# The instruction placed ahead of the GpSimd row gathers in the expert and combine stages

A Trainium2 kernel in raw Bass, reviewed for correctness before it was run.

## The reference

~~~python
import numpy as np
import jax
import jax.numpy as jnp
def _softmax(x, axis=-1):
    return jax.nn.softmax(x, axis=axis)
def _gelu(x):
    return jax.nn.gelu(x, approximate=True)
def _silu(x):
    return jax.nn.silu(x)
def _sigmoid(x):
    return jax.nn.sigmoid(x)
def _layernorm(x, axis=-1, eps=1e-05):
    m = jnp.mean(x, axis=axis, keepdims=True)
    v = jnp.var(x, axis=axis, keepdims=True)
    return (x - m) / jnp.sqrt(v + eps)
def _scatter_add(tgt, idx, src, axis=0):
    return tgt.at[idx].add(src)
def _segment_sum(src, seg, n):
    return jax.ops.segment_sum(src, seg, n)
kernel_name = 'mk_recurrent_d1_jaxref_r4_51abd4'
def setup_inputs(seed: int=0):
    np.random.seed(seed)
    _w = jnp.asarray
    def _L0_attn_setup():
        import jax, jax.numpy as jnp
        import numpy as np
        H, HKV, HD = (16, 4, 128)
        def _rope(x, cos, sin):
            xr = x.reshape(*x.shape[:-1], HD // 2, 2)
            a, b = (xr[..., 0], xr[..., 1])
            c = cos[None, :, None, :]
            s = sin[None, :, None, :]
            return jnp.stack([a * c - b * s, a * s + b * c], axis=-1).reshape(x.shape)
        key = jax.random.key(seed)
        ks = jax.random.split(key, 5)
        B, T, C = (2, 512, 512)
        std = 0.02
        return {'x': jax.random.normal(ks[0], (B, T, C), jnp.float32), 'Wq': jax.random.normal(ks[1], (C, H * HD), jnp.float32) * std, 'bq': jnp.zeros((H * HD,), jnp.float32), 'Wk': jax.random.normal(ks[2], (C, HKV * HD), jnp.float32) * std, 'bk': jnp.zeros((HKV * HD,), jnp.float32), 'Wv': jax.random.normal(ks[3], (C, HKV * HD), jnp.float32) * std, 'bv': jnp.zeros((HKV * HD,), jnp.float32), 'Wo': jax.random.normal(ks[4], (H * HD, C), jnp.float32) * std, 'bo': jnp.zeros((C,), jnp.float32)}
    _L0_attn_in = _L0_attn_setup()
    def _L0_ffn_setup():
        import jax, jax.numpy as jnp
        import numpy as np
        E = 32
        K = 6
        H = 512
        I = 256
        T = 512
        CAP = 192
        SCALE = 1.5
        SWIGLU_LIMIT = 10.0
        key = jax.random.key(seed)
        ks = jax.random.split(key, 9)
        def s(k, shape, fan):
            return jax.random.normal(k, shape, jnp.float32) * fan ** (-0.5)
        return {'x': jax.random.normal(ks[0], (1, T, H), jnp.float32), 'gate_w': s(ks[1], (E, H), H), 'bias': jax.random.normal(ks[2], (E,), jnp.float32) * 0.01, 'w_gate': s(ks[3], (E, I, H), H), 'w_up': s(ks[4], (E, I, H), H), 'w_down': s(ks[5], (E, H, I), I), 'sg': s(ks[6], (I, H), H), 'su': s(ks[7], (I, H), H), 'sd': s(ks[8], (H, I), I)}
    _L0_ffn_in = _L0_ffn_setup()
    _d = {'L0_attn_x': _L0_attn_in['x'], 'L0_attn_Wq': _L0_attn_in['Wq'], 'L0_attn_bq': _L0_attn_in['bq'], 'L0_attn_Wk': _L0_attn_in['Wk'], 'L0_attn_bk': _L0_attn_in['bk'], 'L0_attn_Wv': _L0_attn_in['Wv'], 'L0_attn_bv': _L0_attn_in['bv'], 'L0_attn_Wo': _L0_attn_in['Wo'], 'L0_attn_bo': _L0_attn_in['bo'], 'L0_ffn_gate_w': _L0_ffn_in['gate_w'], 'L0_ffn_bias': _L0_ffn_in['bias'], 'L0_ffn_w_gate': _L0_ffn_in['w_gate'], 'L0_ffn_w_up': _L0_ffn_in['w_up'], 'L0_ffn_w_down': _L0_ffn_in['w_down'], 'L0_ffn_sg': _L0_ffn_in['sg'], 'L0_ffn_su': _L0_ffn_in['su'], 'L0_ffn_sd': _L0_ffn_in['sd']}
    _x0 = _d['L0_attn_x']
    _d['L0_attn_x'] = jax.random.normal(jax.random.fold_in(jax.random.key(seed), 1), (1, 2048, 512), dtype=_x0.dtype)
    del _x0
    return _d
def reference(L0_attn_x, L0_attn_Wq, L0_attn_bq, L0_attn_Wk, L0_attn_bk, L0_attn_Wv, L0_attn_bv, L0_attn_Wo, L0_attn_bo, L0_ffn_gate_w, L0_ffn_bias, L0_ffn_w_gate, L0_ffn_w_up, L0_ffn_w_down, L0_ffn_sg, L0_ffn_su, L0_ffn_sd):
    def _L0_attn_ref(x, Wq, bq, Wk, bk, Wv, bv, Wo, bo):
        import jax, jax.numpy as jnp
        import numpy as np
        H, HKV, HD = (16, 4, 128)
        def _rope(x, cos, sin):
            xr = x.reshape(*x.shape[:-1], HD // 2, 2)
            a, b = (xr[..., 0], xr[..., 1])
            c = cos[None, :, None, :]
            s = sin[None, :, None, :]
            return jnp.stack([a * c - b * s, a * s + b * c], axis=-1).reshape(x.shape)
        B, T, C = x.shape
        G = H // HKV
        q = (x @ Wq + bq).reshape(B, T, H, HD)
        k = (x @ Wk + bk).reshape(B, T, HKV, HD)
        v = (x @ Wv + bv).reshape(B, T, HKV, HD)
        theta = 1.0 / 10000.0 ** (jnp.arange(0, HD, 2, dtype=jnp.float32) / HD)
        freqs = jnp.arange(T, dtype=jnp.float32)[:, None] * theta[None, :]
        cos, sin = (jnp.cos(freqs), jnp.sin(freqs))
        q = _rope(q, cos, sin)
        k = _rope(k, cos, sin)
        q = q.transpose(0, 2, 1, 3).reshape(B, G, HKV, T, HD)
        k = k.transpose(0, 2, 1, 3)
        v = v.transpose(0, 2, 1, 3)
        scale = 1.0 / np.sqrt(H).astype(np.float32)
        scores = jnp.einsum('bgjtd,bjsd->bgjts', q, k) * scale
        mask = jnp.tril(jnp.ones((T, T), dtype=bool))
        scores = jnp.where(mask[None, None, None], scores, -jnp.inf)
        wei = jax.nn.softmax(scores, axis=-1)
        out = jnp.einsum('bgjts,bjsd->bgjtd', wei, v)
        out = out.transpose(0, 3, 1, 2, 4).reshape(B, T, H * HD)
        return out @ Wo + bo
    def _L0_ffn_ref(x, gate_w, bias, w_gate, w_up, w_down, sg, su, sd):
        import jax, jax.numpy as jnp
        import numpy as np
        E = 32
        K = 6
        H = 512
        I = 256
        T = 512
        CAP = 192
        SCALE = 1.5
        SWIGLU_LIMIT = 10.0
        B, S, Hd = x.shape
        h = x.reshape(-1, Hd)
        logits = h @ gate_w.T
        scores = jnp.sqrt(jax.nn.softplus(logits))
        _, topk_idx = jax.lax.top_k(scores + bias[None, :], K)
        topk_w = jnp.take_along_axis(scores, topk_idx, axis=1)
        topk_w = topk_w / jnp.sum(topk_w, axis=-1, keepdims=True)
        topk_w = topk_w * SCALE
        eid = topk_idx.reshape(-1)
        onehot = jax.nn.one_hot(eid, E, dtype=jnp.int32)
        pos = jnp.cumsum(onehot, axis=0) - 1
        pos = jnp.take_along_axis(pos, eid[:, None], axis=1)[:, 0]
        valid = pos < CAP
        pos = jnp.where(valid, pos, CAP)
        h_rep = jnp.repeat(h, K, axis=0)
        xb = jnp.zeros((E, CAP + 1, Hd), x.dtype).at[eid, pos].set(h_rep)
        g = jnp.einsum('ech,eih->eci', xb, w_gate)
        u = jnp.einsum('ech,eih->eci', xb, w_up)
        inter = jax.nn.silu(g) * u
        yb = jnp.einsum('eci,ehi->ech', inter, w_down)
        w_slot = jnp.where(valid, topk_w.reshape(-1), 0.0)
        y = yb[eid, pos] * w_slot[:, None]
        routed = y.reshape(-1, K, Hd).sum(axis=1)
        si = jax.nn.silu(h @ sg.T) * (h @ su.T)
        si = jnp.clip(si, -SWIGLU_LIMIT, SWIGLU_LIMIT)
        shared = si @ sd.T
        return (routed + shared).reshape(B, S, Hd)
    x = L0_attn_x
    xn = _layernorm(x, axis=-1)
    s = _L0_attn_ref(xn, L0_attn_Wq, L0_attn_bq, L0_attn_Wk, L0_attn_bk, L0_attn_Wv, L0_attn_bv, L0_attn_Wo, L0_attn_bo)
    g = _silu(_L0_ffn_ref(xn, L0_ffn_gate_w, L0_ffn_bias, L0_ffn_w_gate, L0_ffn_w_up, L0_ffn_w_down, L0_ffn_sg, L0_ffn_su, L0_ffn_sd))
    x = x + s * g
    return x
_drawn_inputs = setup_inputs
def setup_inputs(seed=0):
    import zlib
    import numpy as np
    out = dict(_drawn_inputs(seed))
    spreads = {'L0_attn_bq': (0.0, 0.8),
     'L0_attn_bk': (0.0, 0.8),
     'L0_attn_bv': (0.0, 0.1),
     'L0_attn_bo': (0.0, 0.1)}
    factors = {'L0_attn_Wq': 8.0,
     'L0_attn_Wk': 8.0,
     'L0_attn_Wv': 4.703,
     'L0_ffn_gate_w': 3.037,
     'L0_ffn_bias': 8.0,
     'L0_ffn_w_gate': 2.903,
     'L0_ffn_w_up': 2.718,
     'L0_ffn_w_down': 2.733}
    for name, (base, spread) in spreads.items():
        noise = np.random.default_rng([zlib.crc32(name.encode()), seed]).standard_normal(out[name].shape)
        drawn = base * np.exp(spread * noise) if base else spread * noise
        out[name] = jnp.asarray(drawn.astype(out[name].dtype))
    for name, factor in factors.items():
        out[name] = (out[name] * factor).astype(out[name].dtype)
    return out
~~~

## The kernel before

This version passed the check below.

Parts that the change does not touch are left out, as marked.

~~~python
from contextlib import ExitStack
import numpy as np
import concourse.bass as bass
from concourse import mybir
F32 = mybir.dt.float32
F32R = mybir.dt.float32r
BF16 = mybir.dt.bfloat16
U32 = mybir.dt.uint32
ACT = mybir.ActivationFunctionType
ALU = mybir.AluOpType
AX = mybir.AxisListType
P = 128
T, C = 2048, 512
HEADS, KV, HD = 16, 4, 128
G = HEADS // KV
E, K, CAP = 32, 6, 192
I = 256
NT, NC = T // P, C // P
TG, NG = 512, T // 512
NI = I // P
HALF = CAP // 2
ROUTE_SCALE = 1.5
CLIP = 10.0
EPS = 1e-5
FAR = float(1 << 20)
QSCALE = HEADS ** -0.5
ROPED = HEADS + KV
C_ID, C_MASK, C_UPPER, C_ONES, C_ITEM, C_BASE = 0, 128, 256, 384, 512, 544
C_END = 576
# ... lines 30 to 48 left out
def project(nc, ins, d, keep):
    with ExitStack() as ctx:
        sb = lambda n, s, dt=F32: ctx.enter_context(nc.sbuf_tensor(n, s, dt))
        sem = lambda n: ctx.enter_context(nc.semaphore(n))
# ... lines 53 to 89 left out
        p_t = ctx.enter_context(nc.psum_tensor("p_t", [P, 2, 512], F32))
        p_p = ctx.enter_context(nc.psum_tensor("p_p", [P, 4, 512], F32))
        p_v = ctx.enter_context(nc.psum_tensor("p_v", [P, 2, 512], F32))
        ident = cst[:, C_ID:C_ID + P]
        p_logit = p_p[:, 2, :].rearrange("p (n e) -> p n e", e=E)
        p_pos = p_t[:, 0, :].rearrange("p (n e) -> p n e", e=E)
# ... lines 96 to 117 left out
        PAIRS = ROPED // 2
# ... lines 119 to 121 left out
        def _(sp):
# ... lines 123 to 139 left out
            for u in range(NG):
                sp.sem_inc(rot_stored[u], 16)
            def store(n):
                for u in range(NG):
# ... lines 144 to 158 left out
            for k in range(4):
                sp.wait_ge(row_stored[k], 16 * 8)
        @block.gpsimd
        def _(pool):
            pool.memset(zero_u[:, :], 0).then_inc(zero_ready, 1)
# ... lines 164 to 173 left out
        def _(act):
            act.dma_start(cst[:, :], ins["cst"]).then_inc(const_loaded, 16)
            act.dma_start(gw[:, :, :], ins["gate_w"]).then_inc(const_loaded, 16)
            act.dma_start(bv[:, :], ins["bv"]).then_inc(const_loaded, 16)
# ... lines 178 to 209 left out
            def head(n, b, count):
                for u in range(NG):
                    act.wait_ge(qk_psum, 4 * n + u + 1)
                    act.wait_ge(t2_done, 4 * n + u + 3)
                    h = HD // 2
                    nc.scalar.activation(swapped[0:h, u % 2, :], p_p[h:P, u, :], ACT.Identity, bias=w_raw[h:P, b, C:C + 1])
                    nc.scalar.activation(swapped[h:P, u % 2, :], p_p[0:h, u, :], ACT.Identity, bias=w_raw[0:h, b, C:C + 1])\
                      .then_inc(swap_ready, 1)
                    if u == 1 and count is not None:
# ... lines 219 to 243 left out
        def _(dve):
# ... lines 245 to 253 left out
            dve.wait_ge(const_loaded, 64)
            v.tensor_copy(ones_b[:, :], cst[:, C_ONES:C_ONES + P])
            v.tensor_copy(upper_b[:, :], cst[:, C_UPPER:C_UPPER + P])
            v.tensor_copy(one_r[:, :], cst[0:1, C_ONES:C_ONES + P])
            v.tensor_copy(gw_hi[:, :, :], gw[:, :, :])
            link(v.tensor_copy(bv_hi[:, :], bv[:, :]))
            v.tensor_tensor(gw_lo[:, :, :], gw[:, :, :], gw_hi[:, :, :].bitcast(F32), ALU.subtract)
            v.tensor_tensor(bv_lo[:, :], bv[:, :], bv_hi[:, :].bitcast(F32), ALU.subtract)
            for q in range(NG):
# ... lines 263 to 272 left out
                link(v.reciprocal(rstd[:, s], sd[:, s]))
                link(v.tensor_tensor(tmp[:, s], rstd[:, s], rstd[:, s], ALU.mult))
                link(v.tensor_tensor(tmp[:, s], tmp[:, s], var[:, s], ALU.mult))
                link(v.tensor_scalar(tmp[:, s], tmp[:, s], -0.5, 1.5, ALU.mult, ALU.add))
                link(v.tensor_tensor(rstd[:, s], rstd[:, s], tmp[:, s], ALU.mult))
                for t in range(4 * q, 4 * q + 4):
                    v.tensor_scalar(xn[:, t, :], xn[:, t, :], mv[:, t, 0:1], rstd[:, t:t + 1],
                                    ALU.subtract, ALU.mult).then_inc(xn_ready, 1)
            dve.wait_ge(wv_hi_ready, 1)
            v.tensor_tensor(wv_lo[:, :, :], wv[:, :, :], wv_hi[:, :, :].bitcast(F32), ALU.subtract).then_inc(wv_ready, 1)
# ... lines 283 to 289 left out
            link(v.tensor_copy(logit, p_logit))
            v.scalar_tensor_tensor(ra, logit, -1.0, logit, ALU.mult, ALU.min).then_inc(na_ready, 1)
            dve.wait_ge(exp_ready, 1)
            publish(v.tensor_scalar(rc, rb, 1.0, None, ALU.add), lnin_ready)
            link(v.scalar_tensor_tensor(ra, rc, -1.0, rb, ALU.add, ALU.subtract))
            link(v.reciprocal(hot(0), rc))
            link(v.scalar_tensor_tensor(ra, ra, -1.0, hot(0), ALU.mult, ALU.mult))
            link(v.scalar_tensor_tensor(ra, logit, 0.0, ra, ALU.max, ALU.add))
            dve.wait_ge(ln_ready, 1)
            v.scalar_tensor_tensor(rb, hot(1), 2e-35, ra, ALU.max, ALU.add).then_inc(sp_ready, 1)
            dve.wait_ge(sqrt_ready, 1)
            link(v.reciprocal(rc, ra))
            link(v.tensor_tensor(rc, rc, rb, ALU.mult))
            link(v.tensor_tensor(ra, ra, rc, ALU.add))
            link(v.tensor_scalar(ra, ra, 0.5, None, ALU.mult))
            score = ra
            link(v.tensor_tensor(rb, score, ebias[:, :].unsqueeze(1).to_broadcast([P, NT, E]), ALU.add))
# ... lines 307 to 312 left out
            link(v.tensor_copy(topf[:, :, :], topi[:, :, :]))
            item = cst[:, C_ITEM:C_ITEM + E].unsqueeze(1).to_broadcast([P, NT, E])
            for k in range(K):
                last = v.tensor_tensor(hot(k), item, topf[:, :, k:k + 1].to_broadcast([P, NT, E]), ALU.is_equal)
# ... lines 317 to 326 left out
            for k in range(K):
                link(v.tensor_tensor(rc, hot(k), score, ALU.mult))
                link(v.tensor_reduce(wk[:, k, :], rc, AX.X, ALU.add))
            dve.wait_ge(pos_ready, 1)
            link(v.tensor_scalar(rb, p_pos, float(CAP), FAR, ALU.is_ge, ALU.mult))
            link(v.tensor_tensor(rb, p_pos, rb, ALU.add))
            link(v.tensor_tensor(rb, rb, cst[:, C_BASE:C_BASE + E].unsqueeze(1).to_broadcast([P, NT, E]), ALU.add))
            for k in range(K):
                link(v.tensor_tensor(rc, hot(k), rb, ALU.mult))
                link(v.tensor_reduce(dk[:, k, :], rc, AX.X, ALU.add))
            v.tensor_copy(scat[:, :, :], dk[:, :, :]).then_inc(route_ready, 1)
# ... lines 338 to 342 left out
            link(v.tensor_scalar(held, dk[:, :, :], FAR, None, ALU.is_lt))
            link(v.tensor_tensor(wk[:, :, :], wk[:, :, :], held, ALU.mult))
            for k in range(K):
                v.scalar_tensor_tensor(keep["weight"][:, k, :], wk[:, k, :], ROUTE_SCALE, wrec[:, :], ALU.mult, ALU.mult)
            link(v.tensor_tensor(dk[:, :, :], dk[:, :, :], held, ALU.mult))
            link(v.tensor_copy(keep["slot"][:, :, :], dk[:, :, :]))
            def weight_lo(b, count):
                dve.wait_ge(w_hi_ready, count)
                v.tensor_tensor(w_lo[:, b, :], w_raw[:, b, 0:C], w_hi[:, b, :].bitcast(F32), ALU.subtract).then_inc(w_ready, 1)
            def rotate(n, u, scale):
                dve.wait_ge(t2_done, 4 * n + u + 5)
                v.scalar_tensor_tensor(t1[:, u, :], t1[:, u, :], scale, t2[:, u, :],
                                       ALU.mult, ALU.add).then_inc(rot_ready, 1)
            def head(n, b, scale, more):
                for u in range(NG):
# ... lines 358 to 360 left out
                    v.scalar_tensor_tensor(t1[:, u, :], p_p[:, u, :], w_raw[:, b, C:C + 1], rope[:, 0, cols],
                                           ALU.add, ALU.mult)
                    v.scalar_tensor_tensor(t2[:, u, :], swapped[:, u % 2, :], scale, rope[:, 1, cols],
                                           ALU.mult, ALU.mult).then_inc(t2_done, 1)
                    if u:
                        rotate(n, u - 1, scale)
# ... lines 367 to 369 left out
            dve.wait_ge(rope_loaded, 16)
            dve.sem_inc(t2_done, 4)
            weight_lo(0, 1)
            with dve.Fori(0, HEADS // 2) as i:
# ... lines 374 to 383 left out
            for g in range(NG):
                for i in range(NI):
                    dve.wait_ge(silu_ready, NI * g + i + 1)
                    link(v.tensor_tensor(t1[:, i, :], t1[:, i, :], p_p[:, 2 + i, :], ALU.mult))
                    link(v.tensor_scalar(t1[:, i, :], t1[:, i, :], CLIP, -CLIP, ALU.min, ALU.max))
                    if g:
# ... lines 390 to 462 left out
def attend(nc, ins, d, keep):
    UNITS = [4 * (r + 1) for r in range(NG)]
    BEFORE = [sum(UNITS[:r]) for r in range(NG)]
    HU = sum(UNITS)
    JU = G * HU
    JT = JU + G * NG
    SRING, TRING, PRING, NRING = 5, 2, 4, 8
    LAG = 2
    TAIL = 5
    with ExitStack() as ctx:
        sb = lambda n, s, dt=F32: ctx.enter_context(nc.sbuf_tensor(n, s, dt))
        ps = lambda n, s: ctx.enter_context(nc.psum_tensor(n, s, F32))
        sem = lambda n: ctx.enter_context(nc.semaphore(n))
# ... lines 476 to 487 left out
        ident_b, mask_b = sb("ident_b", [P, P], BF16), sb("mask_b", [P, P], BF16)
        cst = keep["cst"]
        ident, ones = cst[:, C_ID:C_ID + P], cst[:, C_ONES:C_ONES + P]
        p_s, p_t, p_o = ps("p_s", [P, SRING, 512]), ps("p_tr", [P, TRING, 512]), ps("p_o", [P, 512])
        const_ready = sem("const_ready")
# ... lines 493 to 502 left out
        SCORE_CREDIT, PV_CREDIT = HU, 16
        block = ctx.enter_context(nc.Block())
        groups = [(g, r) for g in range(G) for r in range(NG)]
        def rows(g, r):
            return [(i, 16 * g + 4 * r + i, r + 1) for i in range(4)]
        def chunk_index(g, r, i, c):
# ... lines 509 to 539 left out
        def _(sp):
# ... lines 541 to 558 left out
            for b in range(2):
                sp.sem_inc(out_stored[b], 16)
            with sp.Fori(0, KV) as j:
                for r in range(NG):
# ... lines 563 to 567 left out
            for b in range(2):
                sp.wait_ge(out_stored[b], 16 + 16 * KV * len(groups) // 2)
        @block.gpsimd
        def _(pool):
            def split(hi, lo, raw, done, count):
                blocks = lambda m: m.rearrange("p (a b) -> p a b", b=P) if len(m.shape) == 2 else m
                nc.gpsimd.tensor_tensor(blocks(hi), blocks(raw), ones.unsqueeze(1).to_broadcast([P, TG // P, P]),
                                        ALU.mult).then_inc(split_hi, 1)
                pool.wait_ge(split_hi, count)
                nc.gpsimd.tensor_tensor(lo, raw, hi.bitcast(F32), ALU.subtract).then_inc(done, 1)
            for s in (q_split, k_split, v_split):
                pool.sem_inc(s, 4)
            with pool.Fori(0, KV) as j:
                at = [0]
# ... lines 582 to 599 left out
        def _(act):
            act.sem_inc(exp_done, SRING)
            with act.Fori(0, KV) as j:
                ahead = []
# ... lines 604 to 606 left out
                def exp(g, r, i, c):
# ... lines 608 to 610 left out
                    nc.scalar.activation(prob[:, r % 2, i, c * TG:c * TG + w], p_s[:, m % SRING, 0:w], ACT.Exp,
                                         bias=neg_max[:, row % NRING:row % NRING + 1],
                                         accum_out=chunk_sum[:, r % 2, i, c:c + 1]).then_inc(exp_done, 1)
                def chunk(g, r, i, c):
# ... lines 615 to 643 left out
        def _(dve):
            v = nc.vector
            v.tensor_copy(mask_b[:, :], cst[:, C_MASK:C_MASK + P]).then_inc(const_ready, 1)
            v.tensor_copy(ident_b[:, :], ident).then_inc(const_ready, 1)
            dve.sem_inc(out_ready, 2)
            with dve.Fori(0, KV) as j:
                def chunk(g, r, i, c):
# ... lines 651 to 675 left out
                def out(g, r, _):
# ... lines 677 to 679 left out
                    dve.wait_ge(out_stored[n % 2], 16 * (8 * j + n // 2) + 16)
                    v.tensor_tensor(head_out[:, n % 2, :], p_o[:, :], inv_cols[:, n % 2, :], ALU.mult).then_inc(out_ready, 1)
                do = {"chunk": chunk, "unit": unit, "sums": lambda *_: None, "out": out}
                for what, *at in opening():
# ... lines 684 to 688 left out
        def _(pe):
            pe.wait_ge(const_ready, 2)
            pe.sem_inc(scores_ready, SCORE_CREDIT)
            pe.sem_inc(pv_done, PV_CREDIT)
            with pe.Fori(0, KV) as j:
                waiting = []
# ... lines 695 to 722 left out
                        return pt_ready, JU * j + unit_index(g, r, k) + 1
                    return cols_ready, 16 * j + 4 * g + r + 1
                def unit(g, r, k):
                    b = bank_index(g, r, k)
                    if b >= TRING:
                        pe.wait_ge(*bank_free(b))
                    for i in range(first_row(r, k), 4):
                        if k == 0:
                            pe.wait_ge(exp_done, JU * j + chunk_index(g, r, i, r) + 1 + SRING)
                        last = nc.tensor.transpose(p_t[:, b % TRING, i * P:(i + 1) * P], prob[:, r % 2, i, k * P:(k + 1) * P], ident)
                    last.then_inc(bank_filled, 1)
                    waiting.append((g, r, k))
                    if len(waiting) > LAG:
                        multiply(*waiting.pop(0))
                def sums(g, r, _):
                    b = bank_index(g, r, UNITS[r])
                    pe.wait_ge(inv_ready, 16 * j + 4 * g + r + 1)
                    pe.wait_ge(*bank_free(b))
                    for i in range(4):
                        last = nc.tensor.transpose(p_t[:, b % TRING, i * P:(i + 1) * P],
                                                   inv_sum[:, r % 2, i:i + 1].to_broadcast([P, P]), ident)
                    last.then_inc(bank_filled, 1)
                do = {"chunk": chunk, "unit": unit, "sums": sums, "out": lambda *_: None}
                for what, *at in opening():
                    do[what](*at)
                for n in range(len(groups)):
                    for what, *at in plan(n):
                        do[what](*at)
                while waiting:
                    multiply(*waiting.pop(0))
def experts(nc, ins, d, keep):
    with ExitStack() as ctx:
        sb = lambda n, s, dt=F32: ctx.enter_context(nc.sbuf_tensor(n, s, dt))
        ps = lambda n, s: ctx.enter_context(nc.psum_tensor(n, s, F32))
        sem = lambda n: ctx.enter_context(nc.semaphore(n))
        both = lambda n: [sem(f"{n}{b}") for b in range(2)]
        index = sb("index", [HALF, 2, 2], U32)
        rows = sb("rows", [HALF, 2, 2, C])
        gu_raw, dn_raw = sb("gu_raw", [P, 2, NC, 2 * I]), sb("dn_raw", [P, 2, NI, C])
        gu_hi, gu_lo = sb("gu_hi", [P, 2, NC, 2 * I], F32R), sb("gu_lo", [P, 2, NC, 2 * I], F32R)
        dn_hi, dn_lo = sb("dn_hi", [P, 2, NI, C], F32R), sb("dn_lo", [P, 2, NI, C], F32R)
        et_hi, et_lo = sb("et_hi", [P, 2, 2, 2 * CAP], F32R), sb("et_lo", [P, 2, 2, 2 * CAP], F32R)
        silu, inner = sb("silu", [P, 2, NI * CAP]), sb("inner", [P, 2, NI * CAP])
        in_hi, in_lo = sb("in_hi", [P, 2, NI, CAP], F32R), sb("in_lo", [P, 2, NI, CAP], F32R)
        rows_out = sb("rows_out", [HALF, 2, 2, C])
        wo_raw = sb("wo_raw", [P, 1, C])
        wo_hi, wo_lo = keep["wo_hi"], keep["wo_lo"]
        ident = keep["cst"][0:HALF, C_ID:C_ID + HALF]
        ones = keep["cst"][:, C_ONES:C_ONES + P]
        p_x, p_gu, p_y = ps("p_x", [P, 2, 512]), ps("p_gu", [P, 2, 2, 512]), ps("p_y", [P, 2, 512])
        index_loaded, gathered, w_loaded, stored = (both(n) for n in ("index_loaded", "gathered", "ew_loaded", "stored"))
        wo_loaded, wo_hi_ready, wo_ready = sem("wo_loaded"), sem("wo_hi_ready"), sem("wo_ready")
        gu_hi_ready, gu_ready = sem("gu_hi_ready"), sem("gu_ready")
        dn_hi_ready, dn_ready = sem("dn_hi_ready"), sem("dn_ready")
        x_psum, et_hi_ready, et_ready = sem("x_psum"), sem("et_hi_ready"), sem("et_ready")
        gu_done, silu_ready, inner_ready, in_hi_ready, in_ready = (
            sem(n) for n in ("gu_done", "esilu_ready", "inner_ready", "in_hi_ready", "in_ready"))
        y_done, y_evicted, given = sem("y_done"), sem("y_evicted"), sem("given")
        block = ctx.enter_context(nc.Block())
        PAIRS = E // 2 - 1
        CR = 2
        @block.sync
        def _(sp):
            def load(e, b):
                if not isinstance(e, int):
                    sp.wait_ge(gathered[b], 16 * (e - b))
                for h in range(2):
                    sp.dma_start(index[:, b, h:h + 1], d["slot_token"][bass.ds(e * CAP + h * HALF, HALF), :])\
                      .then_inc(index_loaded[b], 16)
                sp.wait_ge(gu_ready, e + 1)
                sp.dma_start(gu_raw[:, b, :, :], ins["wgu"][bass.ds(e, 1)].rearrange("e p c n -> p (e c) n")).then_inc(w_loaded[b], 16)
                sp.wait_ge(dn_ready, e + 1)
                sp.dma_start(dn_raw[:, b, :, :], ins["wdn"][bass.ds(e, 1)].rearrange("e p c n -> p (e c) n")).then_inc(w_loaded[b], 16)
            load(0, 0)
            load(1, 1)
            sp.dma_start(wo_raw[:, :, :], ins["wo"][:, PAIRS:PAIRS + 1, :]).then_inc(wo_loaded, 16)
            with sp.Fori(0, PAIRS) as i:
                sp.wait_ge(wo_ready, i + 1)
                sp.dma_start(wo_raw[:, :, :], ins["wo"][:, bass.ds(i, 1), :]).then_inc(wo_loaded, 16)
                for b in range(2):
                    load(2 * i + b + 2, b)
            for b in range(2):
                sp.wait_ge(stored[b], 16 * (E // 2) + 16)
        @block.gpsimd
        def _(pool):
            def gather(e, b):
                pool.wait_ge(x_psum, e + 1)
                pool.wait_ge(index_loaded[b], 16 * (e - b) + 32)
                pool.wait_ge(given, 1)
                for h in range(2):
                    pool.indirect_dma_start(rows[:, b, h, :], None, d["xn"],
                                            bass.IndirectOffsetOnAxis(ap=index[:, b, h:h + 1], axis=0),
                                            bounds_check=T - 1, oob_is_err=False).then_inc(gathered[b], 16)
            def split_down(e, b):
                pool.wait_ge(w_loaded[b], 16 * (e - b) + 32)
                pool.wait_ge(y_done, e + 1)
                blocks = lambda m: m.rearrange("p a (u v) -> p (a u) v", v=P)
                nc.gpsimd.tensor_tensor(blocks(dn_hi[:, b, :, :]), blocks(dn_raw[:, b, :, :]),
                                        ones.unsqueeze(1).to_broadcast([P, NI * C // P, P]), ALU.mult).then_inc(dn_hi_ready, 1)
                pool.wait_ge(dn_hi_ready, e + 1)
                nc.gpsimd.tensor_tensor(dn_lo[:, b, :, :], dn_raw[:, b, :, :], dn_hi[:, b, :, :].bitcast(F32),
                                        ALU.subtract).then_inc(dn_ready, 1)
            pool.sem_inc(dn_ready, CR)
            pool.sem_inc(given, 1)
            gather(0, 0)
            gather(1, 1)
            with pool.Fori(0, PAIRS) as i:
                for b in range(2):
                    split_down(2 * i + b, b)
                    gather(2 * i + b + 2, b)
            split_down(E - 2, 0)
            split_down(E - 1, 1)
        @block.scalar
        def _(act):
            def weights(e, b):
                act.wait_ge(w_loaded[b], 16 * (e - b) + 32)
                act.wait_ge(gu_done, e + 1)
                nc.scalar.activation(gu_hi[:, b, :, :], gu_raw[:, b, :, :], ACT.Copy).then_inc(gu_hi_ready, 1)
            def tokens(e, b):
                act.wait_ge(x_psum, e + 1 + CR)
                nc.scalar.activation(et_hi[:, b, :, :], p_x[:, :, 0:2 * CAP], ACT.Copy).then_inc(et_hi_ready, 1)
            def gate(e, b):
                act.wait_ge(gu_done, e + 1 + CR)
                nc.scalar.activation(silu[:, b, :], p_gu[:, b, 0, 0:NI * CAP], ACT.Silu).then_inc(silu_ready, 1)
            def evict(e, b):
                act.wait_ge(y_done, e + 1 + CR)
                act.wait_ge(stored[b], 8 * (e - b) + 16)
                nc.scalar.activation(rows_out[:, b, :, :], p_y[0:HALF, :, :], ACT.Copy).then_inc(y_evicted, 1)
            def store(e, b):
                act.wait_ge(y_evicted, e + 1 + 1)
                act.dma_start(d["expert"].rearrange("(e h p) c -> e p h c", h=2, p=HALF)[bass.ds(e, 1)]
                              .rearrange("e p h c -> p (e h) c"), rows_out[:, b, :, :]).then_inc(stored[b], 16)
            def project_weights(h, count):
                act.wait_ge(wo_loaded, 16 * count)
                nc.scalar.activation(wo_hi[:, bass.ds(h, 1), :], wo_raw[:, :, :], ACT.Copy).then_inc(wo_hi_ready, 1)
            for b in range(2):
                act.sem_inc(stored[b], 16)
            act.sem_inc(y_evicted, 1)
            weights(0, 0)
            tokens(0, 0)
# ... lines 863 to 882 left out
        def _(dve):
# ... lines 884 to 892 left out
            def gate(e, b):
                dve.wait_ge(silu_ready, e + 1)
                v.tensor_tensor(inner[:, b, :], silu[:, b, :], p_gu[:, b, 1, 0:NI * CAP], ALU.mult).then_inc(inner_ready, 1)
                dve.wait_ge(inner_ready, e + 1)
                dve.wait_ge(y_done, e + 1)
                flat = lambda m: m[:, b, :, :].rearrange("p i n -> p (i n)")
                v.tensor_copy(flat(in_hi), inner[:, b, :]).then_inc(in_hi_ready, 1)
                dve.wait_ge(in_hi_ready, e + 1)
                v.tensor_tensor(flat(in_lo), inner[:, b, :], flat(in_hi).bitcast(F32), ALU.subtract).then_inc(in_ready, 1)
            def project_weights(h, count):
                dve.wait_ge(wo_hi_ready, count)
                v.tensor_tensor(wo_lo[:, bass.ds(h, 1), :], wo_raw[:, :, :],
                                wo_hi[:, bass.ds(h, 1), :].bitcast(F32), ALU.subtract).then_inc(wo_ready, 1)
            dve.sem_inc(gu_ready, CR)
            weights(0, 0)
            tokens(0, 0)
# ... lines 909 to 923 left out
        def _(pe):
            def tokens(e, b):
# ... lines 926 to 930 left out
                for c in range(NC):
                    for h in range(2):
                        x = (c % 2) * CAP + h * HALF
                        last = nc.tensor.transpose(p_x[:, c // 2, x:x + HALF], rows[:, b, h, c * P:(c + 1) * P], ident)
                last.then_inc(x_psum, 1)
            def gate_up(e, b):
# ... lines 937 to 946 left out
            def down(e, b):
                pe.wait_ge(dn_ready, e + 1 + CR)
                pe.wait_ge(in_ready, e + 1 + CR)
                pe.wait_ge(y_evicted, e + 1)
                for h in range(2):
                    for i in range(NI):
                        a = slice(h * HALF, (h + 1) * HALF)
                        last = three_passes(nc, p_y[0:HALF, h, :], in_hi[:, b, i, a], in_lo[:, b, i, a],
                                            dn_hi[:, b, i, :], dn_lo[:, b, i, :], i == 0, i == NI - 1)
                last.then_inc(y_done, 1)
            pe.sem_inc(x_psum, CR)
            pe.sem_inc(gu_done, CR)
            pe.sem_inc(y_done, CR)
            pe.sem_inc(in_ready, CR)
            tokens(0, 0)
            gate_up(0, 0)
            tokens(1, 1)
            with pe.Fori(0, PAIRS) as i:
                for b in (1, 0):
                    e = 2 * i + 2 - b
                    gate_up(e, b)
                    down(e - 1, 1 - b)
                    tokens(e + 1, 1 - b)
            gate_up(E - 1, 1)
            down(E - 2, 0)
            down(E - 1, 1)
def combine(nc, ins, d, keep, out):
    with ExitStack() as ctx:
        sb = lambda n, s, dt=F32: ctx.enter_context(nc.sbuf_tensor(n, s, dt))
        sem = lambda n: ctx.enter_context(nc.semaphore(n))
        both = lambda n: [sem(f"{n}{b}") for b in range(2)]
        o_raw = sb("o_raw", [P, 2, HEADS, P])
        o_hi, o_lo = sb("o_hi", [P, 2, HEADS, P], F32R), sb("o_lo", [P, 2, HEADS, P], F32R)
        chosen = sb("chosen", [P, 2, K, C])
        shared, x = sb("shared", [P, 2, C]), sb("x_in", [P, 2, C])
        mixed, gate, result = sb("mixed", [P, 2, C]), sb("gate", [P, 2, C]), sb("result", [P, 2, C])
        bias = sb("bias", [P, C])
        slot = sb("slot_now", [P, 2, K], U32)
        wo_hi, wo_lo = keep["wo_hi"], keep["wo_lo"]
        p_s = ctx.enter_context(nc.psum_tensor("p_proj", [P, 2, 512], F32))
        o_loaded, row_loaded, chosen_loaded, written = (both(n) for n in ("o_loaded", "row_loaded", "chosen_loaded", "written"))
        bias_loaded, slot_ready = sem("bias_loaded"), sem("slot_ready")
        o_hi_ready, o_ready, s_done = sem("o_hi_ready"), sem("o_ready"), sem("s_done")
        mix_chain, gate_ready, end_chain, result_ready = sem("mix_chain"), sem("gate_ready"), sem("end_chain"), sem("result_ready")
        given = sem("given2")
        block = ctx.enter_context(nc.Block())
        CR = 2
        @block.sync
        def _(sp):
            def load(t, b):
                sp.wait_ge(o_ready, t + 1)
                sp.dma_start(o_raw[:, b, :, :], d["o"].rearrange("h p n -> p h n")[:, :, bass.ds(t * P, P)]).then_inc(o_loaded[b], 16)
                sp.wait_ge(result_ready, t + 1)
                sp.dma_start(shared[:, b, :], d["shared"][bass.ds(t * P, P), :]).then_inc(row_loaded[b], 16)
                sp.dma_start(x[:, b, :], ins["x"][bass.ds(t * P, P), :]).then_inc(row_loaded[b], 16)
            def store(t, b):
                sp.wait_ge(result_ready, t + 1 + CR)
                sp.dma_start(out[bass.ds(t * P, P), :], result[:, b, :]).then_inc(written[b], 16)
            sp.dma_start(bias[:, :], ins["bo"][0].partition_broadcast(P)).then_inc(bias_loaded, 16)
            load(0, 0)
            load(1, 1)
            with sp.Fori(0, NT // 2 - 1) as i:
                for b in range(2):
                    store(2 * i + b, b)
                    load(2 * i + b + 2, b)
            for b in range(2):
                store(NT - 2 + b, b)
            for b in range(2):
                sp.wait_ge(written[b], 8 * NT + 16)
        @block.gpsimd
        def _(pool):
            with pool.Fori(0, NT // 2) as i:
                for b in range(2):
                    pool.wait_ge(slot_ready, 2 * i + b + 1)
                    pool.wait_ge(given, 1)
                    for k in range(K):
                        pool.indirect_dma_start(chosen[:, b, k, :], None, d["expert"],
                                                bass.IndirectOffsetOnAxis(ap=slot[:, b, k:k + 1], axis=0),
                                                bounds_check=E * CAP - 1, oob_is_err=False).then_inc(chosen_loaded[b], 16)
        @block.scalar
        def _(act):
            def tile(t, b):
                act.wait_ge(o_loaded[b], 8 * (t - b) + 16)
                act.wait_ge(s_done, t + 1)
                nc.scalar.activation(o_hi[:, b, :, :], o_raw[:, b, :, :], ACT.Copy).then_inc(o_hi_ready, 1)
            def gates(t, b):
                act.wait_ge(mix_chain, K * t + K)
                nc.scalar.activation(gate[:, b, :], mixed[:, b, :], ACT.Silu).then_inc(gate_ready, 1)
            act.sem_inc(given, 1)
            for b in range(2):
                act.sem_inc(written[b], 16)
            with act.Fori(0, NT // 2) as i:
                for b in range(2):
                    tile(2 * i + b, b)
                    gates(2 * i + b, b)
        @block.vector
        def _(dve):
            v = nc.vector
            def tile(t, b, ahead):
                dve.wait_ge(o_hi_ready, t + 1)
                v.tensor_tensor(o_lo[:, b, :, :], o_raw[:, b, :, :], o_hi[:, b, :, :].bitcast(F32), ALU.subtract).then_inc(o_ready, 1)
                dve.wait_ge(row_loaded[b], 16 * (t - b) + 32)
                dve.wait_ge(chosen_loaded[b], 8 * K * (t - b) + 16 * K)
                for k in range(K):
                    if k:
                        dve.wait_ge(mix_chain, K * t + k)
                    v.scalar_tensor_tensor(mixed[:, b, :], chosen[:, b, k, :], keep["weight"][:, k, bass.ds(t, 1)],
                                           mixed[:, b, :] if k else shared[:, b, :], ALU.mult, ALU.add).then_inc(mix_chain, 1)
                if ahead:
                    next_slots(t + 2, b)
            def next_slots(t, b):
                if not (isinstance(t, int) and t < 2):
                    dve.wait_ge(mix_chain, K * (t - 1))
                v.tensor_copy(slot[:, b, :], keep["slot"][:, :, bass.ds(t, 1)].rearrange("p k t -> p (k t)")).then_inc(slot_ready, 1)
            def finish(t, b):
                dve.wait_ge(s_done, t + 1 + CR)
                dve.wait_ge(written[b], 8 * (t - b) + 16)
                v.tensor_tensor(result[:, b, :], p_s[:, b, :], bias[:, :], ALU.add).then_inc(end_chain, 1)
                dve.wait_ge(end_chain, 2 * t + 1)
                dve.wait_ge(gate_ready, t + 1)
                v.tensor_tensor(result[:, b, :], result[:, b, :], gate[:, b, :], ALU.mult).then_inc(end_chain, 1)
                dve.wait_ge(end_chain, 2 * t + 2)
                v.tensor_tensor(result[:, b, :], result[:, b, :], x[:, b, :], ALU.add).then_inc(result_ready, 1)
            dve.sem_inc(o_ready, CR)
            dve.sem_inc(result_ready, CR)
            dve.wait_ge(bias_loaded, 16)
            next_slots(0, 0)
# ... lines 1074 to 1088 left out
        def _(pe):
            pe.sem_inc(s_done, CR)
            with pe.Fori(0, NT // 2) as i:
                for b in range(2):
# ... lines 1093 to 1099 left out
def build(nc, ins, out):
    d = {
        "xn": nc.dram_tensor("xn_rows", (T, C), F32).ap(),
        "qk": nc.dram_tensor("qk_heads", (ROPED, P, T), F32).ap(),
        "v": nc.dram_tensor("v_rows", (T, KV * HD), F32).ap(),
        "o": nc.dram_tensor("o_heads", (HEADS, P, T), F32).ap(),
        "slot_token": nc.dram_tensor("slot_token", (E * CAP, 1), U32).ap(),
        "expert": nc.dram_tensor("expert_rows", (E * CAP, C), F32).ap(),
        "shared": nc.dram_tensor("shared_rows", (T, C), F32).ap(),
    }
    with ExitStack() as ctx:
        sb = lambda n, s, dt=F32: ctx.enter_context(nc.sbuf_tensor(n, s, dt))
        keep = {"cst": sb("cst", [P, C_END]), "slot": sb("slot", [P, K, NT], U32), "weight": sb("weight", [P, K, NT])}
        project(nc, ins, d, keep)
        nc.disable_value_cache = True
        attend(nc, ins, d, keep)
        keep["wo_hi"], keep["wo_lo"] = sb("wo_hi", [P, HEADS, C], F32R), sb("wo_lo", [P, HEADS, C], F32R)
        experts(nc, ins, d, keep)
        combine(nc, ins, d, keep, out)
def lay_out(L0_attn_x, L0_attn_Wq, L0_attn_bq, L0_attn_Wk, L0_attn_bk, L0_attn_Wv, L0_attn_bv, L0_attn_Wo,
            L0_attn_bo, L0_ffn_gate_w, L0_ffn_bias, L0_ffn_w_gate, L0_ffn_w_up, L0_ffn_w_down, L0_ffn_sg,
# ... lines 1121 to 1128 left out
    wqk = np.concatenate([w.reshape(ROPED, NC, P, HD).transpose(0, 2, 1, 3).reshape(ROPED, P, NC * HD),
                          b[:, :, None]], axis=2)
    def rows(m):
        m = np.swapaxes(np.asarray(m), -1, -2)
        m = m.reshape(*m.shape[:-2], m.shape[-2] // P, P, m.shape[-1])
        return np.swapaxes(m, -3, -2)
    return {
        "x": a(np.asarray(L0_attn_x).reshape(T, C)),
        "wqk": a(wqk),
        "wv": a(rows(np.asarray(L0_attn_Wv).T)),
        "bv": a(np.asarray(L0_attn_bv).reshape(1, -1)),
        "wo": a(rows(np.asarray(L0_attn_Wo).T)),
        "bo": a(np.asarray(L0_attn_bo).reshape(1, -1)),
        "gate_w": a(rows(L0_ffn_gate_w)),
        "ebias": a(np.asarray(L0_ffn_bias)),
        "wgu": a(np.concatenate([rows(L0_ffn_w_gate), rows(L0_ffn_w_up)], axis=3)),
        "wdn": a(rows(L0_ffn_w_down)),
        "sgu": a(np.concatenate([rows(L0_ffn_sg), rows(L0_ffn_su)], axis=2)),
        "sdn": a(rows(L0_ffn_sd)),
        "cst": constant_table(),
        "rope": rope_table(),
        "tok": (np.arange(NT, dtype=np.uint32)[None, :] * P + np.arange(P, dtype=np.uint32)[:, None]).astype(np.uint32),
    }
def kernel(**inputs):
# ... lines 1153 to 1156 left out
    ins = {n: nc.dram_tensor(f"in_{n}", v.shape, mybir.dt.from_np(v.dtype), kind="ExternalInput").ap()
           for n, v in arrays.items()}
    out = nc.dram_tensor("out", (T, C), F32, kind="ExternalOutput").ap()
# ... lines 1160 to 1163 left out
~~~

## The change

Both stages fetch rows with indirect DMAs from the GpSimd queue, and each group of gathers used to sit behind a wait on a semaphore (`given`, `given2`) raised once at the start of the stage. The change drops these two semaphores. In their place a helper, `turn`, issues one tiny GpSimd multiply into a private one-element tile. The real waits on indices and free buffers then come before an ordinary engine instruction, and the gathers follow it in the same queue.

~~~diff
--- before.py
+++ after.py
@@ -749,16 +749,18 @@
                     for what, *at in plan(n):
                         do[what](*at)
                 while waiting:
                     multiply(*waiting.pop(0))
+def turn(nc, tick, source):
+    nc.gpsimd.tensor_tensor(tick[:, :], source[0:1, 0:1], source[0:1, 0:1], ALU.mult)
 def experts(nc, ins, d, keep):
     with ExitStack() as ctx:
         sb = lambda n, s, dt=F32: ctx.enter_context(nc.sbuf_tensor(n, s, dt))
         ps = lambda n, s: ctx.enter_context(nc.psum_tensor(n, s, F32))
         sem = lambda n: ctx.enter_context(nc.semaphore(n))
         both = lambda n: [sem(f"{n}{b}") for b in range(2)]
         index = sb("index", [HALF, 2, 2], U32)
-        rows = sb("rows", [HALF, 2, 2, C])
+        rows, tick = sb("rows", [HALF, 2, 2, C]), sb("tick", [1, 1])
         gu_raw, dn_raw = sb("gu_raw", [P, 2, NC, 2 * I]), sb("dn_raw", [P, 2, NI, C])
         gu_hi, gu_lo = sb("gu_hi", [P, 2, NC, 2 * I], F32R), sb("gu_lo", [P, 2, NC, 2 * I], F32R)
         dn_hi, dn_lo = sb("dn_hi", [P, 2, NI, C], F32R), sb("dn_lo", [P, 2, NI, C], F32R)
         et_hi, et_lo = sb("et_hi", [P, 2, 2, 2 * CAP], F32R), sb("et_lo", [P, 2, 2, 2 * CAP], F32R)
@@ -776,9 +778,9 @@
         dn_hi_ready, dn_ready = sem("dn_hi_ready"), sem("dn_ready")
         x_psum, et_hi_ready, et_ready = sem("x_psum"), sem("et_hi_ready"), sem("et_ready")
         gu_done, silu_ready, inner_ready, in_hi_ready, in_ready = (
             sem(n) for n in ("gu_done", "esilu_ready", "inner_ready", "in_hi_ready", "in_ready"))
-        y_done, y_evicted, given = sem("y_done"), sem("y_evicted"), sem("given")
+        y_done, y_evicted = sem("y_done"), sem("y_evicted")
         block = ctx.enter_context(nc.Block())
         PAIRS = E // 2 - 1
         CR = 2
         @block.sync
@@ -807,9 +809,9 @@
         def _(pool):
             def gather(e, b):
                 pool.wait_ge(x_psum, e + 1)
                 pool.wait_ge(index_loaded[b], 16 * (e - b) + 32)
-                pool.wait_ge(given, 1)
+                turn(nc, tick, ones)
                 for h in range(2):
                     pool.indirect_dma_start(rows[:, b, h, :], None, d["xn"],
                                             bass.IndirectOffsetOnAxis(ap=index[:, b, h:h + 1], axis=0),
                                             bounds_check=T - 1, oob_is_err=False).then_inc(gathered[b], 16)
@@ -822,9 +824,8 @@
                 pool.wait_ge(dn_hi_ready, e + 1)
                 nc.gpsimd.tensor_tensor(dn_lo[:, b, :, :], dn_raw[:, b, :, :], dn_hi[:, b, :, :].bitcast(F32),
                                         ALU.subtract).then_inc(dn_ready, 1)
             pool.sem_inc(dn_ready, CR)
-            pool.sem_inc(given, 1)
             gather(0, 0)
             gather(1, 1)
             with pool.Fori(0, PAIRS) as i:
                 for b in range(2):
@@ -979,17 +980,16 @@
         o_hi, o_lo = sb("o_hi", [P, 2, HEADS, P], F32R), sb("o_lo", [P, 2, HEADS, P], F32R)
         chosen = sb("chosen", [P, 2, K, C])
         shared, x = sb("shared", [P, 2, C]), sb("x_in", [P, 2, C])
         mixed, gate, result = sb("mixed", [P, 2, C]), sb("gate", [P, 2, C]), sb("result", [P, 2, C])
-        bias = sb("bias", [P, C])
+        bias, tick = sb("bias", [P, C]), sb("tick_c", [1, 1])
         slot = sb("slot_now", [P, 2, K], U32)
         wo_hi, wo_lo = keep["wo_hi"], keep["wo_lo"]
         p_s = ctx.enter_context(nc.psum_tensor("p_proj", [P, 2, 512], F32))
         o_loaded, row_loaded, chosen_loaded, written = (both(n) for n in ("o_loaded", "row_loaded", "chosen_loaded", "written"))
         bias_loaded, slot_ready = sem("bias_loaded"), sem("slot_ready")
         o_hi_ready, o_ready, s_done = sem("o_hi_ready"), sem("o_ready"), sem("s_done")
         mix_chain, gate_ready, end_chain, result_ready = sem("mix_chain"), sem("gate_ready"), sem("end_chain"), sem("result_ready")
-        given = sem("given2")
         block = ctx.enter_context(nc.Block())
         CR = 2
         @block.sync
         def _(sp):
@@ -1017,9 +1017,9 @@
         def _(pool):
             with pool.Fori(0, NT // 2) as i:
                 for b in range(2):
                     pool.wait_ge(slot_ready, 2 * i + b + 1)
-                    pool.wait_ge(given, 1)
+                    turn(nc, tick, keep["cst"])
                     for k in range(K):
                         pool.indirect_dma_start(chosen[:, b, k, :], None, d["expert"],
                                                 bass.IndirectOffsetOnAxis(ap=slot[:, b, k:k + 1], axis=0),
                                                 bounds_check=E * CAP - 1, oob_is_err=False).then_inc(chosen_loaded[b], 16)
@@ -1031,9 +1031,8 @@
                 nc.scalar.activation(o_hi[:, b, :, :], o_raw[:, b, :, :], ACT.Copy).then_inc(o_hi_ready, 1)
             def gates(t, b):
                 act.wait_ge(mix_chain, K * t + K)
                 nc.scalar.activation(gate[:, b, :], mixed[:, b, :], ACT.Silu).then_inc(gate_ready, 1)
-            act.sem_inc(given, 1)
             for b in range(2):
                 act.sem_inc(written[b], 16)
             with act.Fori(0, NT // 2) as i:
                 for b in range(2):
~~~

## The check

The check is the build for the chip, then a run in the instruction-level simulator with its race detector on. The run must end, and the outputs must be finite and agree with the reference within bounds. The ways it can end:

A. it passes
B. a data race: two accesses to the same memory (SBUF, PSUM or DRAM) that nothing orders, a PSUM bank conflict among them
C. a semaphore race: a wait that different increments can meet, or an increment or clear that is not ordered with a wait and can change what the wait sees
D. deadlock or hang: instructions wait on each other for ever, whether the build finds the cycle, the simulator stops, or the run times out
E. NaN or inf turns up in an output or on the way
F. wrong values: finite, but they differ from the reference by more than the check allows
G. a read of memory that was never written or still holds another tile's data, or an access out of bounds
H. the build refuses the kernel: no space, an operand or instruction that the hardware rules do not allow, or a check of the builder such as low-precision accumulation
I. the chip stops the program with an error

## The review, before the run

**Removed semaphores.** `given` was raised once and waited on at 1, so it ordered no data. The diff removes both increments and both waits, so no wait is left unsatisfied and no deadlock arises.

**Gather ordering in `experts`.**
- `index` is protected by `pool.wait_ge(index_loaded[b], 16 * (e - b) + 32)`. Two loads of 16 per expert give 32, 64, and so on.
- `rows` is protected by `pool.wait_ge(x_psum, e + 1)` with a credit of 2, so expert e waits for the transposes of e-2.
- Both waits still precede the DMAs in the Pool queue. The h=1 gather already ran without a wait of its own.
- SP's `gathered[b]` wait at `16 * (e - b)` still matches 32 per expert.

**Gather ordering in `combine`.** `slot` is protected by `slot_ready` at t+1. `chosen[b]` is free because the slot copy for t waits on `mix_chain` at `K * (t - 1)`, which is the end of tile t-2. `chosen_loaded[b]` still gets 96 per tile.

**Operands of `turn`.** `ones[0:1, 0:1]` and `keep["cst"][0:1, 0:1]` come from `cst`, loaded in `project` and only read afterwards. The types are F32 throughout, shapes are [1, 1], and no PSUM operand goes to GpSimd. `tick` is never read, so values, NaN and uninitialised reads are not at stake.

**Space.** `experts` holds about 185,400 bytes per partition including `wo_hi`, `wo_lo` and `keep`; `combine` holds about 165,000. A four-byte tile fits under roughly 208 KiB.

**The new buffer `tick`.** Every `turn` writes the same four bytes: 32 times in `experts`, 16 times in `combine`. The instruction has no `then_inc`, so its completion can only be established through a later Pool compute instruction that signals, or through a drain.

- **`experts` loop.** Between two turns stands `split_down`, with `pool.wait_ge(dn_hi_ready, e + 1)` on a Pool instruction issued after the previous turn. With in-order completion that wait covers it.
- **`experts` prologue.** `gather(0, 0)` and `gather(1, 1)` run back to back. The second waits for `x_psum` >= 2, met by PE's initial `pe.sem_inc(x_psum, CR)`, and for `index_loaded[1]` >= 32, met by SP's loads. Neither follows the first turn. The two writes of `tick` have only program order between them.
- **`combine` loop.** Turn t waits for `slot_ready` at t+1. The copy behind it follows the gathers of tile t-2 at the latest. Nothing leads from turn t-1 to turn t, which leaves 15 adjacent pairs of write-after-write.

**Is Pool program order enough?** In silicon it probably is. The Trainium skill's GPSIMD reference gives partition 0 to core 0, and its hazard concerns partitions written by a different core.

The code is stricter than that. In `split_down`, `dn_hi` is written and then read on the same partitions, hence by the same core. Yet a dedicated `dn_hi_ready` stands between the two instructions, and the shown code has no other waiter for it. `split` in `attend` does the same with `split_hi`.

On DVE, the loop with `link(v.tensor_reduce(wk[:, k, :], rc, AX.X, ALU.add))` links every reduce before `rc` is overwritten, although elsewhere only the last of several instructions is linked. This suggests the detector does not accept queue order on one engine as ordering. `tick` would be the only visible buffer outside TensorE that relies on it.

If the detector exempts write-after-write on one engine, everything else here is sound and the kernel passes.

**Least trust:** `nc.gpsimd.tensor_tensor(tick[:, :], ...)` in `turn`, with one shared destination and no completion signal. The first exposed pair is in the `experts` prologue.

A 42%, B 49%, C 2%, D 2%, E 0%, F 1%, G 1%, H 3%, I 0%

Forecast: B.

## The result

The version failed with a data race.

~~~text
RaceCondition: Single-core race (core 0)
WRITE(tick) without proper synchronization with prior op WRITE(tick) which is Pool instruction #298, but this WRITE is only synchronized with Pool instructions through #297.
Prior Instruction I-13683 :  PL TensorTensor wait:S[index_loaded0]>=32 out=[dt.float32@tick_set:[[1, 1], [1, 1]]] in=[dt.float32@cst_set+384:[[576, 1], [1, 1]], dt.float32@cst_set+384:[[576, 1], [1, 1]]] op=AluOpType.mult 
Current Instruction I-13692 :  PL TensorTensor wait:S[index_loaded1]>=32 out=[dt.float32@tick_set:[[1, 1], [1, 1]]] in=[dt.float32@cst_set+384:[[576, 1], [1, 1]], dt.float32@cst_set+384:[[576, 1], [1, 1]]] op=AluOpType.mult 
~~~

## The repair

A later version passed the same check. Against the failing version:

~~~diff
--- before.py
+++ after.py
@@ -744,20 +744,21 @@
                     last.then_inc(bank_filled, 1)
                 do = {"chunk": chunk, "unit": unit, "sums": sums, "out": lambda *_: None}
                 for what, *at in opening():
                     do[what](*at)
                 for n in range(len(groups)):
                     for what, *at in plan(n):
                         do[what](*at)
                 while waiting:
                     multiply(*waiting.pop(0))
-def turn(nc, tick, source):
-    nc.gpsimd.tensor_tensor(tick[:, :], source[0:1, 0:1], source[0:1, 0:1], ALU.mult)
+def turn(nc, tick, source, turned, n):
+    nc.gpsimd.wait_ge(turned, n + 1)
+    nc.gpsimd.tensor_tensor(tick[:, :], source[0:1, 0:1], source[0:1, 0:1], ALU.mult).then_inc(turned, 1)
 def experts(nc, ins, d, keep):
     with ExitStack() as ctx:
         sb = lambda n, s, dt=F32: ctx.enter_context(nc.sbuf_tensor(n, s, dt))
         ps = lambda n, s: ctx.enter_context(nc.psum_tensor(n, s, F32))
         sem = lambda n: ctx.enter_context(nc.semaphore(n))
         both = lambda n: [sem(f"{n}{b}") for b in range(2)]
         index = sb("index", [HALF, 2, 2], U32)
         rows, tick = sb("rows", [HALF, 2, 2, C]), sb("tick", [1, 1])
         gu_raw, dn_raw = sb("gu_raw", [P, 2, NC, 2 * I]), sb("dn_raw", [P, 2, NI, C])
@@ -773,19 +774,19 @@
         ones = keep["cst"][:, C_ONES:C_ONES + P]
         p_x, p_gu, p_y = ps("p_x", [P, 2, 512]), ps("p_gu", [P, 2, 2, 512]), ps("p_y", [P, 2, 512])
         index_loaded, gathered, w_loaded, stored = (both(n) for n in ("index_loaded", "gathered", "ew_loaded", "stored"))
         wo_loaded, wo_hi_ready, wo_ready = sem("wo_loaded"), sem("wo_hi_ready"), sem("wo_ready")
         gu_hi_ready, gu_ready = sem("gu_hi_ready"), sem("gu_ready")
         dn_hi_ready, dn_ready = sem("dn_hi_ready"), sem("dn_ready")
         x_psum, et_hi_ready, et_ready = sem("x_psum"), sem("et_hi_ready"), sem("et_ready")
         gu_done, silu_ready, inner_ready, in_hi_ready, in_ready = (
             sem(n) for n in ("gu_done", "esilu_ready", "inner_ready", "in_hi_ready", "in_ready"))
-        y_done, y_evicted = sem("y_done"), sem("y_evicted")
+        y_done, y_evicted, turned = sem("y_done"), sem("y_evicted"), sem("turned")
         block = ctx.enter_context(nc.Block())
         PAIRS = E // 2 - 1
         CR = 2
         @block.sync
         def _(sp):
             def load(e, b):
                 if not isinstance(e, int):
                     sp.wait_ge(gathered[b], 16 * (e - b))
                 for h in range(2):
@@ -804,33 +805,34 @@
                 for b in range(2):
                     load(2 * i + b + 2, b)
             for b in range(2):
                 sp.wait_ge(stored[b], 16 * (E // 2) + 16)
         @block.gpsimd
         def _(pool):
             def gather(e, b):
                 pool.wait_ge(x_psum, e + 1)
                 pool.wait_ge(index_loaded[b], 16 * (e - b) + 32)
-                turn(nc, tick, ones)
+                turn(nc, tick, ones, turned, e)
                 for h in range(2):
                     pool.indirect_dma_start(rows[:, b, h, :], None, d["xn"],
                                             bass.IndirectOffsetOnAxis(ap=index[:, b, h:h + 1], axis=0),
                                             bounds_check=T - 1, oob_is_err=False).then_inc(gathered[b], 16)
             def split_down(e, b):
                 pool.wait_ge(w_loaded[b], 16 * (e - b) + 32)
                 pool.wait_ge(y_done, e + 1)
                 blocks = lambda m: m.rearrange("p a (u v) -> p (a u) v", v=P)
                 nc.gpsimd.tensor_tensor(blocks(dn_hi[:, b, :, :]), blocks(dn_raw[:, b, :, :]),
                                         ones.unsqueeze(1).to_broadcast([P, NI * C // P, P]), ALU.mult).then_inc(dn_hi_ready, 1)
                 pool.wait_ge(dn_hi_ready, e + 1)
                 nc.gpsimd.tensor_tensor(dn_lo[:, b, :, :], dn_raw[:, b, :, :], dn_hi[:, b, :, :].bitcast(F32),
                                         ALU.subtract).then_inc(dn_ready, 1)
             pool.sem_inc(dn_ready, CR)
+            pool.sem_inc(turned, 1)
             gather(0, 0)
             gather(1, 1)
             with pool.Fori(0, PAIRS) as i:
                 for b in range(2):
                     split_down(2 * i + b, b)
                     gather(2 * i + b + 2, b)
             split_down(E - 2, 0)
             split_down(E - 1, 1)
         @block.scalar
@@ -980,19 +982,19 @@
         o_hi, o_lo = sb("o_hi", [P, 2, HEADS, P], F32R), sb("o_lo", [P, 2, HEADS, P], F32R)
         chosen = sb("chosen", [P, 2, K, C])
         shared, x = sb("shared", [P, 2, C]), sb("x_in", [P, 2, C])
         mixed, gate, result = sb("mixed", [P, 2, C]), sb("gate", [P, 2, C]), sb("result", [P, 2, C])
         bias, tick = sb("bias", [P, C]), sb("tick_c", [1, 1])
         slot = sb("slot_now", [P, 2, K], U32)
         wo_hi, wo_lo = keep["wo_hi"], keep["wo_lo"]
         p_s = ctx.enter_context(nc.psum_tensor("p_proj", [P, 2, 512], F32))
         o_loaded, row_loaded, chosen_loaded, written = (both(n) for n in ("o_loaded", "row_loaded", "chosen_loaded", "written"))
-        bias_loaded, slot_ready = sem("bias_loaded"), sem("slot_ready")
+        bias_loaded, slot_ready, turned = sem("bias_loaded"), sem("slot_ready"), sem("turned_c")
         o_hi_ready, o_ready, s_done = sem("o_hi_ready"), sem("o_ready"), sem("s_done")
         mix_chain, gate_ready, end_chain, result_ready = sem("mix_chain"), sem("gate_ready"), sem("end_chain"), sem("result_ready")
         block = ctx.enter_context(nc.Block())
         CR = 2
         @block.sync
         def _(sp):
             def load(t, b):
                 sp.wait_ge(o_ready, t + 1)
                 sp.dma_start(o_raw[:, b, :, :], d["o"].rearrange("h p n -> p h n")[:, :, bass.ds(t * P, P)]).then_inc(o_loaded[b], 16)
@@ -1009,22 +1011,23 @@
                 for b in range(2):
                     store(2 * i + b, b)
                     load(2 * i + b + 2, b)
             for b in range(2):
                 store(NT - 2 + b, b)
             for b in range(2):
                 sp.wait_ge(written[b], 8 * NT + 16)
         @block.gpsimd
         def _(pool):
+            pool.sem_inc(turned, 1)
             with pool.Fori(0, NT // 2) as i:
                 for b in range(2):
                     pool.wait_ge(slot_ready, 2 * i + b + 1)
-                    turn(nc, tick, keep["cst"])
+                    turn(nc, tick, keep["cst"], turned, 2 * i + b)
                     for k in range(K):
                         pool.indirect_dma_start(chosen[:, b, k, :], None, d["expert"],
                                                 bass.IndirectOffsetOnAxis(ap=slot[:, b, k:k + 1], axis=0),
                                                 bounds_check=E * CAP - 1, oob_is_err=False).then_inc(chosen_loaded[b], 16)
         @block.scalar
         def _(act):
             def tile(t, b):
                 act.wait_ge(o_loaded[b], 8 * (t - b) + 16)
                 act.wait_ge(s_done, t + 1)
~~~

## Which parts matter

Each of these was run through the same check:

- only the part of the repair at lines 782 to 782 (from `y_done, y_evicted = sem("y_done"), sem("y_evicted")`) of the failing version: failed with a data race, as before
- only the part of the repair at lines 989 to 989 (from `bias_loaded, slot_ready = sem("bias_loaded"), sem("slot_ready")`) of the failing version: failed with a data race, as before
- the repair without its part at lines 828 to 828 (from `gather(0, 0)`) of the failing version: deadlocked ("DeadlockException: Deadlock detected! / simulate(): machine quiescent with 26 timeline(s) still parked — deadlock: /   core 0 I-13684: parked on SemWait { wait: SyncWait { sync_type: semaphore, id: 214, ant_name: Some("turned"), wait_mode: sem_ge_imm, wait_value: Some(1), wait_reg: None }, receive_overhead_ns: 35 }")

## Why

**The fault.** The failing `turn` is one line: `nc.gpsimd.tensor_tensor(tick[:, :], source[0:1, 0:1], source[0:1, 0:1], ALU.mult)`. Within a stage it always writes the same four bytes, and it raises no semaphore, so nothing can wait for its completion directly.

**Which two turns.** The printed instructions wait for `S[index_loaded0]>=32` and `S[index_loaded1]>=32`. The wait in `gather` is `16 * (e - b) + 32`. It gives 32 only for e=0, b=0 and e=1, b=1; the first loop pass already asks for 64. The pair is therefore the prologue, `gather(0, 0)` followed by `gather(1, 1)`.

**Why nothing orders them.**
- Between the two turns, apart from the second turn's own waits, Pool issues only the gathers of expert 0. They raise `gathered[0]`, on which Pool never waits.
- The second turn waits for `x_psum` >= 2, which `pe.sem_inc(x_psum, CR)` meets alone.
- It also waits for `index_loaded[1]` >= 32. SP's loads meet that. `load(1, 1)` has integer `e`, so it skips its `gathered` wait.
- The last Pool event in that chain is `pool.sem_inc(dn_ready, CR)`, needed by SP's `sp.wait_ge(dn_ready, e + 1)` in `load(0, 0)`. It stands in front of the first turn.

That fits the message: the second write is synchronised "through #297" while the first is #298. The tool does not count Pool's queue order as ordering for these two writes.

**The repair.** `.then_inc(turned, 1)` makes completion visible, and `nc.gpsimd.wait_ge(turned, n + 1)` makes the next turn wait for it. With a credit of 1, the value is n + 1 once turns 0 to n-1 have completed, so turn n follows turn n-1. The callers pass `e` (0 to 31) and `2 * i + b` (0 to 15), each value once and in order. This is real ordering between the writes, not a way of hiding them from the check.

**The credit.** In code order, the wait of turn 0 precedes the multiply that carries the increment. Without `pool.sem_inc(turned, 1)` in `experts`, that wait needs 1 while the only other increment sits on the instruction behind it in the same queue. The run without this part deadlocked on `turned` with wait value 1.

**The other parts.** The two semaphore declarations, each tried alone, left the race as before: they supply names that the wait and the increment need, and order nothing themselves.

**Not settled.** The message names only `tick` in `experts`. By the same argument `tick_c` in `combine` has unordered adjacent pairs, since `slot_ready` does not follow the previous turn. No run repaired `experts` alone, so whether `combine` would also be reported is not run. Nor does any run show whether the wait on `dn_hi_ready` would have been enough inside the `experts` loop.

## On a chip

Probably only the checker objects. In the code nothing reads `tick`, and each stage writes the same product every time; the Trainium skill's GPSIMD reference puts partition 0 on one Q7 core, and its stale-read hazard concerns partitions that a different core wrote. No run on a chip is shown.

## The review in hindsight

The forecast was right and named the buffer, the helper and the prologue pair. The deciding step was asking what `gather(1, 1)` waits for and finding that neither condition follows the first turn: "The two writes of `tick` have only program order between them."

The second step was taking the detector's rule from code that had passed: `split_down` puts `pool.wait_ge(dn_hi_ready, e + 1)` between two Pool instructions that use the same partitions. That is evidence that queue order is not accepted. The 42% left on passing covered an exemption for write after write, which the shown code could not exclude.

One step was left open. The review says the prologue wait is met by SP's loads without following SP's own waits back. Doing so leads to `pool.sem_inc(dn_ready, CR)`, ahead of the first turn, and closes the chance that SP carries an ordering from the first turn to the second.

## What to carry to other kernels

When an instruction is added only for its place in a queue, its destination is still a buffer: check what orders repeated writes to one scratch tile, even on one engine and even if nobody reads the tile. Here the race detector did not take Pool's queue order as that ordering. Examine back-to-back prologue calls separately from the loop, because the waits that separate trips inside the loop may be absent there. When an instruction waits on the semaphore that it raises itself, count the first trip: if that first wait is above zero and nothing else raises the semaphore, it waits for its own increment.
